# A change to a kernel

A Trainium2 kernel in raw Bass. Each change is traced through the code before it is run; then its result is given, and at the end why.

## The inputs

From the reference program:

~~~python
kernel_name = 'mk_decoder_postln_d1_seqx_r8_2e690f'
~~~

The reference program's inputs, by name, type and shape:

~~~text
x: float32 [16, 64, 512]
ctx_4096: float32 [16, 64, 512]
L0_xattn_Wq: float32 [1536, 512]
L0_xattn_Wk: float32 [384, 512]
L0_xattn_Wv: float32 [384, 512]
L0_xattn_Wo: float32 [512, 1536]
L0_ffn_w1q: float32 [1376, 128]
L0_ffn_a1: float32 [2, 512]
L0_ffn_b1: float32 [1376, 2]
L0_ffn_w3q: float32 [1376, 128]
L0_ffn_a3: float32 [2, 512]
L0_ffn_b3: float32 [1376, 2]
L0_ffn_w2q: float32 [512, 344]
L0_ffn_a2: float32 [2, 1376]
L0_ffn_b2: float32 [512, 2]
~~~

## The kernel

This version passes the check below. Parts that the changes do not touch are left out, as marked.

~~~python
from contextlib import ExitStack
import numpy as np
import concourse.bass as bass
from concourse import mybir
F32 = mybir.dt.float32
F32R = mybir.dt.float32r
I32 = mybir.dt.int32
ALU = mybir.AluOpType
ACT = mybir.ActivationFunctionType
AX = mybir.AxisListType
P = 128
B, S, D = 16, 64, 512
ROWS = B * S
NT = ROWS // P
HR = ROWS // 2
TH = NT // 2
KD = D // P
H, KV, HD = 16, 4, 96
G = H // KV
CH = G * HD // P
F = 1376
FQ = F // 4
FC = 3
FW = [128, 128, 96]
FQP = sum(FW)
NF = 4 * FC
# ... lines 27 to 32 left out
W = 512
# ... lines 34 to 53 left out
def decoder_layer(nc, xT, xN, ctxT, wqT, wkT, wvT, woT, w1T, w3T, w2T, a13, a2, bb, b2, fwd, inv, ctab, consts, out):
    ctx = ExitStack()
    with ctx:
        arena = ctx.enter_context(nc.sbuf_tensor("arena", [P, 212800 // 4], F32))
        base = nc.sbuf_base - 212800
        def at(name, offset, shape, dt=F32):
            return nc.alloc_sbuf_tensor_at(name, [P] + shape, dt, offset=base + offset)
        oROW, oSTG, oKC, oVB, oS, oU = 0, 16384, 24576, 57344, 81920, 114688
        rows = at("rows", oROW, [NT, D])
        stg = at("stg", oSTG, [4, W])
        KC = at("KC", oKC, [2, KV, ROWS])
# ... lines 65 to 67 left out
        X = at("X", oU, [KD, 2, HR])
# ... lines 69 to 81 left out
        WF = at("WF", oU + 83520, [4, D])
        CORR = at("CORR", oKC, [2, D + 8])
        REP = at("REP", oKC + 4160, [2, D + 8])
        E1 = at("E1", oKC + 8320, [2, D])
        E2 = at("E2", oKC + 12416, [D])
        TE = at("TE", oKC + 14464, [2, LAGS + 7])
# ... lines 88 to 100 stand in the diff
        A13S = at("A13S", oS + 27136, [KD, 96], F32R)
# ... lines 102 to 122 stand in the diff
        ngm = at("ngm", oC + 608, [2, 1])
        es6 = at("es6", oC + 640, [2, TOPK])
        ssum = at("ssum", oC + 704, [NT])
        rsum = at("rsum", oC + 736, [NT])
        nrs = at("nrs", oC + 768, [NT])
# ... lines 128 to 141 left out
        acc = [bank("acc0"), bank("acc1")]
        sc = [bank("sc0"), bank("sc1")]
        pt = [bank("pt0"), bank("pt1")]
        pv = [bank("pv0"), bank("pv1")]
        dftb = [sc[0], sc[1], pt[0], pt[1]]
        def sem(name):
            return ctx.enter_context(nc.semaphore(name))
        stage_in = [sem(f"stage_in{i}") for i in range(4)]
        hi_done, lo_done = sem("hi_done"), sem("lo_done")
        x_in = [sem("x_in0"), sem("x_in1")]
        rows_in, const_in, ctab_in = sem("rows_in"), sem("const_in"), sem("ctab_in")
        folded, xhi_done, xlo_done = sem("folded"), sem("xhi_done"), sem("xlo_done")
        dft_ps, x_copied, squared, odd_sum = sem("dft_ps"), sem("x_copied"), sem("squared"), sem("odd_sum")
        corr_ps, even_copied, corr_built, topped = sem("corr_ps"), sem("even_copied"), sem("corr_built"), sem("topped")
        lag_exps, lag_diff, wf_done = sem("lag_exps"), sem("lag_diff"), sem("wf_done")
        wt_ps, wthi_done, wtlo_done = sem("wt_ps"), sem("wthi_done"), sem("wtlo_done")
        wdft_ps, prods, ysum, yhi_done, ylo_done = sem("wdft_ps"), sem("prods"), sem("ysum"), sem("yhi_done"), sem("ylo_done")
        inv_ps, combined, normed_rows = sem("inv_ps"), sem("combined"), sem("normed_rows")
        x1_ps, x1hi_done, x1lo_done = sem("x1_ps"), sem("x1hi_done"), sem("x1lo_done")
# ... lines 161 to 167 stand in the diff
        othi_done, otlo_done = sem("othi_done"), sem("otlo_done")
        x2_ps, x2hi_done, x2lo_done, xft_done, xfhi_done, xflo_done = (
            sem("x2_ps"), sem("x2hi_done"), sem("x2lo_done"), sem("xft_done"), sem("xfhi_done"), sem("xflo_done"))
        ta_ps, tahi_done, talo_done = sem("ta_ps"), sem("tahi_done"), sem("talo_done")
        gu_ps, silu_done, h_done, hhi_done, hlo_done = (
            sem("gu_ps"), sem("silu_done"), sem("h_done"), sem("hhi_done"), sem("hlo_done"))
        fold_done, hfhi_done, hflo_done, a2_ps = sem("fold_done"), sem("hfhi_done"), sem("hflo_done"), sem("a2_ps")
        t2_ps, t2hi_done, t2lo_done = sem("t2_ps"), sem("t2hi_done"), sem("t2lo_done")
        w2_ps, w2_read, stored = sem("w2_ps"), sem("w2_read"), sem("stored")
        dch, pch = sem("dve_chain"), sem("pool_chain")
        def flat(t):
            return t.rearrange("p a b -> p (a b)")
        items = []
        index = {}
        def add(kind, n, src, hi, lo):
            index[(kind, n)] = len(items)
            items.append((kind, src, hi, lo))
        def add_flat(kind, dram, hi, lo, width, step=W):
            for n in range((width + step - 1) // step):
                a, b = n * step, min(width, (n + 1) * step)
                add(kind, n, dram[:, a:b], hi[:, a:b], lo[:, a:b])
        add_flat("fwd", flat(fwd), flat(DThi[:]), flat(DTlo[:]), KD * 256)
        add_flat("wk", flat(wkT), flat(WKhi[:]), flat(WKlo[:]), KD * KV * HD)
        for c in range(KD):
            add("cx0", c, ctxT[:, c, 0:HR], CXhi[:, c, :], CXlo[:, c, :])
        add_flat("wv", flat(wvT), flat(WVhi[:]), flat(WVlo[:]), KD * KV * HD)
        add_flat("inv", flat(inv), flat(IThi[:]), flat(ITlo[:]), KD * 256)
# ... lines 195 to 206 stand in the diff
                a, b = n * W, min(NW1, (n + 1) * W)
                add(f"w1{w}", n, dram[:, a:b], W1hi[:, w * NW1 + a:w * NW1 + b], W1lo[:, w * NW1 + a:w * NW1 + b])
# ... lines 209 to 222 stand in the diff
        groups += [("kc", 0, m) for m in range(CH)] + [("vc", 0, t) for t in range(TH)]
        groups += [("kc", 1, m) for m in range(CH)] + [("vc", 1, t) for t in range(TH)]
        groups += [("kx", 0, m) for m in range(CH)] + [("vx", 0, t) for t in range(TH)]
        groups += [("q", 0, m) for m in range(CH)]
# ... lines 227 to 239 stand in the diff
            act = g[0] in by_act
            return sum((x[0] in by_act) == act for x in groups[:gidx[g] + 1])
        def acc_bank(g):
            return acc[gidx[g] % 2]
        tuses = [("corr", t) for t in range(NT)] + [("wt", t) for t in range(TH)] + [("inv", t) for t in range(TH)]
# ... lines 245 to 254 left out
        def _(sp):
            def load(kind):
                for n in range(count[kind]):
                    i = index[(kind, n)]
                    if i >= 4:
                        sp.wait_ge(lo_done, i - 3)
                    src = items[i][1]
                    sp.dma_start(stg[0:src.shape[0], i % 4, 0:src.shape[1]], src).then_inc(stage_in[i % 4], 16)
# ... lines 263 to 273 left out
            def move_k(part, h):
                for m in range(CH):
                    kind = ("kx", "kc")[part]
                    sp.wait_ge(acc_act, evac_count((kind, h, m)))
                    sp.dma_start(KC[32 * m:32 * m + 32, part, 3, h * HR:(h + 1) * HR],
                                 KC[96:128, part, m, h * HR:(h + 1) * HR]).then_inc(k_moved, 16)
            def move_q(s, m):
                sp.wait_ge(acc_act, evac_count(("q", s, m)))
                sp.dma_start(QC[32 * m:32 * m + 32, s % 2, :, 3, :],
                             QC[96:128, s % 2, :, m, :]).then_inc(q_moved[s % 2], 16)
            move_k(1, 0)
            move_k(1, 1)
            load("wq0")
            move_k(0, 0)
            for m in range(CH):
# ... lines 289 to 318 stand in the diff
            sp.wait_ge(stored, 16 * NT)
        @block.tensor
        def _(_pe):
            pe = nc.tensor
            def mm3(o, lhs, rhs, first, last):
                pe.matmul(o, lhs[0], rhs[0], start=first, stop=False)
                pe.matmul(o, lhs[0], rhs[1], start=False, stop=False)
                return pe.matmul(o, lhs[1], rhs[0], start=False, stop=last)
            def spectrum(h, done):
                for m in range(4):
                    part, im = divmod(m, 2)
                    for k in range(2):
                        kk = 2 * part + k
                        ins = mm3(dftb[m][:], (DThi[:, kk, im * P:(im + 1) * P], DTlo[:, kk, im * P:(im + 1) * P]),
# ... lines 333 to 340 left out
            def correlate(t):
                h = t // TH
                ps = begin_tbank(("corr", t))
# ... lines 344 to 379 left out
            def begin_acc(g):
                n = gidx[g]
                if n >= 2:
                    prev = groups[n - 2]
                    pe.wait_ge(acc_act if prev[0] in by_act else acc_dve, evac_count(prev))
                return acc[n % 2]
            def keys(kind, h, m):
                ps = begin_acc((kind, h, m))
                ops = (CXhi, CXlo) if kind == "kc" else (Shi[:, h], Slo[:, h])
                for k in range(KD):
                    ins = mm3(ps[:], (WKhi[:, k, m * P:(m + 1) * P], WKlo[:, k, m * P:(m + 1) * P]),
                              (ops[0][:, k, :], ops[1][:, k, :]), k == 0, k == KD - 1)
                ins.then_inc(acc_full, 1)
            def values(kind, h, t):
                ps = begin_acc((kind, h, t))
                ops = (CXhi, CXlo) if kind == "vc" else (Shi[:, h], Slo[:, h])
                for k in range(KD):
                    ins = mm3(ps[:, 0:KV * HD], (ops[0][:, k, t * P:(t + 1) * P], ops[1][:, k, t * P:(t + 1) * P]),
                              (WVhi[:, k, :], WVlo[:, k, :]), k == 0, k == KD - 1)
                ins.then_inc(acc_full, 1)
            def queries(s, m):
                v, h = divmod(s, 2)
                ps = begin_acc(("q", s, m))
                pe.wait_ge(lo_done, last_item(f"wq{v}"))
                for k in range(KD):
# ... lines 405 to 418 stand in the diff
            spectrum(0, dft_ps)
            pe.wait_ge(xlo_done, 8)
            pe.wait_ge(squared, 4)
            pe.wait_ge(x_copied, 4)
# ... lines 423 to 427 left out
            pe.wait_ge(lo_done, last_item("cx0"))
# ... lines 429 to 461 left out
            def score(n):
# ... lines 463 to 471 left out
                for u in range(4):
# ... lines 473 to 475 left out
                    ins = pe.matmul(sc[n % 2][:, u * P:(u + 1) * P], q, KC[0:HD, :, v, b * S:(b + 1) * S],
                                    start=True, stop=True)
                ins.then_inc(scored, 1)
            def turn_probs(n):
# ... lines 480 to 482 left out
                for u in range(4):
                    ins = pe.transpose(pt[n % 2][:, u * P:(u + 1) * P], PX[:, n % 2, u, :], ident)
                ins.then_inc(pt_ps, 1)
            def attend(n):
# ... lines 487 to 489 left out
                if n == 0:
                    pe.wait_ge(x1lo_done, NT)
                    pe.wait_ge(acc_dve, evac_count(("vx", 1, TH - 1)))
                if n >= 2:
                    pe.wait_ge(ot_read, n - 1)
                for j in range(2):
                    b = 8 * h + 2 * i + j
# ... lines 497 to 547 stand in the diff
                ins.then_inc(a2_ps, 1)
            def down(t):
                h = t // TH
# ... lines 551 to 588 stand in the diff
            def hi(kind, wait=None):
                for n in range(count[kind]):
                    i = index[(kind, n)]
                    _, src, dst, _ = items[i]
                    act.wait_ge(stage_in[i % 4], 16 * (i // 4 + 1))
                    act.activation(dst, stg[0:src.shape[0], i % 4, 0:src.shape[1]], ACT.Copy).then_inc(hi_done, 1)
            def x_hi(h):
                for k in range(4):
                    act.wait_ge(folded, 4 * h + k + 1)
                    act.activation(Shi[:, h, k, :], FOLD[:, k, :], ACT.Copy).then_inc(xhi_done, 1)
# ... lines 599 to 694 left out
            def exp_scores(n):
                act.wait_ge(max_ready, n + 1)
                if n >= 2:
                    act.wait_ge(pt_ps, n - 1)
                for u in range(4):
                    ins = act.activation(PX[:, n % 2, u, :], sc[n % 2][:, u * P:(u + 1) * P], ACT.Exp,
# ... lines 701 to 744 stand in the diff
                    act.wait_ge(ta_ps, 1)
                act.activation(X2hi[:, :, (t % TH) * P:(t % TH + 1) * P],
# ... lines 747 to 795 stand in the diff
            chain = [0]
            def link(ins):
                chain[0] += 1
                ins.then_inc(pch, 1)
                pool.wait_ge(pch, chain[0])
            def lo(kind):
                for n in range(count[kind]):
# ... lines 803 to 810 stand in the diff
                    elif kind in ("bb", "b2"):
                        full = BS if kind == "bb" else B2S
                        a = n * W if kind == "bb" else 0
                        w = src.shape[1]
                        pool.tensor_tensor(full[32:64, a:a + w], raw[32:64, :], full[32:64, a:a + w],
                                           ALU.subtract).then_inc(lo_done, 1)
                    else:
                        w = 4 if kind == "a13" else 2
                        d = dhi.rearrange("p (a c) -> p a c", c=32)[:, :, w:2 * w]
                        r = raw.rearrange("p (a c) -> p a c", c=32)[:, :, w:2 * w]
                        pool.tensor_tensor(d, r, d, ALU.subtract).then_inc(lo_done, 1)
# ... lines 822 to 863 left out
            pool.wait_ge(acc_full, gidx[("vc", 0, TH - 1)] + 1)
# ... lines 865 to 868 left out
            product_sums(1)
            lo("wq0")
            lo("wo0")
            def normalise(n):
# ... lines 873 to 921 stand in the diff
            chain = [0]
            def link(ins):
                chain[0] += 1
                ins.then_inc(dch, 1)
# ... lines 926 to 933 left out
            def build_corr(t):
                ps = tbank(("corr", t))
# ... lines 936 to 998 left out
            def layernorm(n):
                t0 = (n % 2) * TH
                link(dve.tensor_scalar(ve[:], mv[:, t0:t0 + TH, 1], EPS, None, ALU.add))
                link(dve.tensor_scalar(y0[:].bitcast(I32), ve[:].bitcast(I32), -0.5, RSQRT_BITS, ALU.mult, ALU.add))
                for _ in range(3):
                    link(dve.tensor_tensor(y1[:], y0[:], y0[:], ALU.mult))
                    link(dve.tensor_tensor(y1[:], y1[:], ve[:], ALU.mult))
                    link(dve.tensor_scalar(y1[:], y1[:], -0.5, 1.5, ALU.mult, ALU.add))
                    link(dve.tensor_tensor(y0[:], y0[:], y1[:], ALU.mult))
                for j in range(TH):
                    t = t0 + j
                    dve.tensor_scalar(rows[:, t, :], rows[:, t, :], mv[:, t, 0:1], y0[:, j:j + 1],
                                      ALU.subtract, ALU.mult).then_inc(normed_rows, 1)
# ... lines 1012 to 1063 left out
            def row_max(n):
# ... lines 1065 to 1068 left out
                dve.tensor_scalar(nb[:, n % 2, :], mx[:, n % 2, :], -SCALE, None, ALU.mult).then_inc(max_ready, 1)
            def probs_out(n):
                dve.wait_ge(pt_ps, n + 1)
                if n >= 2:
                    dve.wait_ge(pv_ps, n - 1)
                dve.tensor_copy(PT[:, n % 2, :], pt[n % 2][:]).then_inc(pt_read, 1)
            def sum_recip(n):
                dve.wait_ge(exped, n + 1)
# ... lines 1077 to 1087 stand in the diff
                dve.tensor_tensor(r, acc_bank(("wo", s, t))[:], r, ALU.add).then_inc(acc_dve, 1)
# ... lines 1089 to 1161 stand in the diff
        return np_.ascontiguousarray(a.T.reshape(-1, P, a.shape[0]).transpose(1, 0, 2))
    x = np_.asarray(inp["x"]).reshape(ROWS, D)
    c = np_.asarray(inp["ctx_4096"]).reshape(ROWS, D)
    order = np_.concatenate([np_.concatenate([np_.arange(HD) + HD * m, 3 * HD + 32 * m + np_.arange(32)]) for m in range(CH)])
    wq = np_.asarray(inp["L0_xattn_Wq"]).reshape(KV, G * HD, D)[:, order]
    wk = np_.asarray(inp["L0_xattn_Wk"])[order]
    wv = np_.asarray(inp["L0_xattn_Wv"])
    wo = np_.asarray(inp["L0_xattn_Wo"]).T.reshape(KV, G * HD, D)[:, order]
# ... lines 1170 to 1180 left out
    w2 = np_.asarray(inp["L0_ffn_w2q"])
# ... lines 1182 to 1184 left out
    a1, a3, a2 = (np_.asarray(inp["L0_ffn_" + n]) for n in ("a1", "a3", "a2"))
# ... lines 1186 to 1216 left out
def kernel(**inputs):
# ... lines 1218 to 1221 left out
    for name, a in _kernel_inputs(np, inputs).items():
        a = np.ascontiguousarray(a)
        arrays[f"in_{name}"] = a
        args.append(nc.dram_tensor(f"in_{name}", a.shape, mybir.dt.from_np(a.dtype), kind="ExternalInput").ap())
    args.append(nc.dram_tensor("out_rows", (ROWS, D), F32, kind="ExternalOutput").ap())
# ... lines 1227 to 1229 left out
~~~

## The check

Each version is built for the chip and then run in the instruction-level simulator with its race detector on. The run must end, and the outputs must be finite and agree with the reference within bounds. A version can fail by a data race, a semaphore race, a deadlock, NaN or inf, wrong values, a read of memory that it has not written, or a refusal by the build. The simulator fills memory that was never written with NaN and refuses most reads of bytes that still belong to an earlier tile. The race detector takes semaphore waits and drains, with what follows from them, as order. Queue order serves between TensorE's matmuls and transposes, except in the row-tile case below; on another engine it does not order a compute instruction's write after an earlier compute instruction's read, whatever the distance. It also counts as data races, when nothing orders them, two engines on one PSUM bank and 32-partition quadrant, reads included; two matmuls from different row tiles of one tiling mode into one bank and quadrant; and two Pool instructions in which different Q7 cores both read or both write the same 16 partitions, the cores being counted from each operand's start partition. A wait on an engine's compute instruction covers its earlier compute instructions. Most reads of SBUF or PSUM bytes last written under another tensor's name are refused, padding included.

## Change 1, to the kernel above

~~~diff
--- before.py
+++ after.py
@@ -88,13 +88,13 @@
         QC = at("QC", oU, [2, 8, G, S])
         WQhi = at("WQhi", oU + 16384, [KD, G * HD], F32R)
         WQlo = at("WQlo", oU + 22528, [KD, G * HD], F32R)
-        WOhi = at("WOhi", oU + 28672, [CH, D], F32R)
-        WOlo = at("WOlo", oU + 34816, [CH, D], F32R)
-        OTF = at("OTF", oU + 40960, [2, G, HR])
-        OThi = at("OThi", oU + 57344, [2, CH, HR], F32R)
-        OTlo = at("OTlo", oU + 69632, [2, CH, HR], F32R)
-        PX = at("PX", oU + 81920, [2, 4, P])
-        PT = at("PT", oU + 86016, [2, W])
+        WOhi = at("WOhi", oU + 28672, [2, CH, D], F32R)
+        WOlo = at("WOlo", oU + 40960, [2, CH, D], F32R)
+        OTF = at("OTF", oU + 53248, [4, G, P])
+        OThi = at("OThi", oU + 61440, [4, CH, P], F32R)
+        OTlo = at("OTlo", oU + 67584, [4, CH, P], F32R)
+        PX = at("PX", oU + 73728, [2, 4, P])
+        PT = at("PT", oU + 77824, [2, W])
         W1hi = at("W1hi", oS, [2 * 4 * FQP], F32R)
         W1lo = at("W1lo", oS + 11264, [2 * 4 * FQP], F32R)
         A2S = at("A2S", oS + 22528, [NF, 96], F32R)
@@ -102,21 +102,21 @@
         B2S = at("B2S", oS + 28672, [D], F32R)
         BS = at("BS", oU + 16384, [2 * 4 * FQP], F32R)
         W2hi = at("W2hi", oU + 28672, [FC, D], F32R)
-        W2lo = at("W2lo", oU + 34816, [FC, D], F32R)
+        W2lo = at("W2lo", oU + 40960, [FC, D], F32R)
         X2hi = at("X2hi", oKC, [KD, HR], F32R)
         X2lo = at("X2lo", oKC + 8192, [KD, HR], F32R)
-        XFhi = at("XFhi", oKC + 16384, [HR], F32R)
-        XFlo = at("XFlo", oKC + 18432, [HR], F32R)
-        TS = at("TS", oKC + 20480, [HR], F32R)
-        T2S = at("T2S", oKC + 22528, [HR], F32R)
-        SG = at("SG", oKC + 24576, [2, HR])
-        HF = at("HF", oKC + 28672, [2, HR])
+        XFhi = at("XFhi", oKC + 16384, [2, HR], F32R)
+        XFlo = at("XFlo", oKC + 20480, [2, HR], F32R)
+        TS = at("TS", oKC + 24576, [2, HR], F32R)
+        T2S = at("T2S", oKC + 28672, [2, HR], F32R)
         Hb = at("Hb", oVB, [4, HR])
         HShi = at("HShi", oVB + 8192, [2, HR], F32R)
         HSlo = at("HSlo", oVB + 12288, [2, HR], F32R)
         XFt = at("XFt", oVB + 16384, [2, P])
-        HFhi = at("HFhi", oU, [FC, HR], F32R)
-        HFlo = at("HFlo", oU + 6144, [FC, HR], F32R)
+        HFhi = at("HFhi", oU, [2, FC, HR], F32R)
+        HFlo = at("HFlo", oU + 53248, [2, FC, HR], F32R)
+        SG = at("SG", oU + 81920, [2, HR])
+        HF = at("HF", oU + 86016, [2, HR])
         oC = oU + 91712
         cst = at("cst", oC, [P + 1])
         T8 = at("T8", oC + 544, [2, 8])
@@ -161,7 +161,7 @@
         acc_full, acc_act, acc_dve = sem("acc_full"), sem("acc_act"), sem("acc_dve")
         k_moved = sem("k_moved")
         q_moved = [sem("q_moved0"), sem("q_moved1")]
-        o_moved = [sem("o_moved0"), sem("o_moved1")]
+        o_moved = [sem(f"o_moved{i}") for i in range(4)]
         scored, max_ready, exped, recips, p_normed = (
             sem("scored"), sem("max_ready"), sem("exped"), sem("recips"), sem("p_normed"))
         pt_ps, pt_read, pv_ps, ot_read = sem("pt_ps"), sem("pt_read"), sem("pv_ps"), sem("ot_read")
@@ -195,12 +195,10 @@
         for c in range(KD):
             add("cx1", c, ctxT[:, c, HR:ROWS], CXhi[:, c, :], CXlo[:, c, :])
         add_flat("wq0", flat(wqT[0]), flat(WQhi[:]), flat(WQlo[:]), KD * G * HD)
-        add_flat("wo0", flat(woT[0]), flat(WOhi[:]), flat(WOlo[:]), CH * D)
-        for v in range(1, KV + 1):
-            if v < KV:
-                add_flat(f"wq{v}", flat(wqT[v]), flat(WQhi[:]), flat(WQlo[:]), KD * G * HD)
-            if v >= 2:
-                add_flat(f"wo{v - 1}", flat(woT[v - 1]), flat(WOhi[:]), flat(WOlo[:]), CH * D)
+        add_flat("wo0", flat(woT[0]), flat(WOhi[:, 0]), flat(WOlo[:, 0]), CH * D)
+        for v in range(1, KV):
+            add_flat(f"wq{v}", flat(wqT[v]), flat(WQhi[:]), flat(WQlo[:]), KD * G * HD)
+            add_flat(f"wo{v}", flat(woT[v]), flat(WOhi[:, v % 2]), flat(WOlo[:, v % 2]), CH * D)
         NW1 = 4 * FQP
         for w, dram in ((0, w1T), (1, w3T)):
             for n in range(3):
@@ -209,14 +207,18 @@
         add("a13", 0, flat(a13), flat(A13S[:]), None)
         for n in range(3):
             add("a2", n, flat(a2[:, 4 * n:4 * n + 4]), flat(A2S[:, 4 * n:4 * n + 4]), None)
+        add_flat("w2", flat(w2T), flat(W2hi[:]), flat(W2lo[:]), FC * D)
         add("b2", 0, b2, B2S[0:96], None)
         for n in range(6):
             a, b = n * W, min(2 * NW1, (n + 1) * W)
             add("bb", n, bb[:, a:b], BS[0:96, a:b], None)
-        add_flat("w2", flat(w2T), flat(W2hi[:]), flat(W2lo[:]), FC * D)
+        TURN_AT = {2: 4, 4: 5, 6: 6, 8: 7}
+        LORA_AT = 10
+        DOWN_AT = {NF + 4: 0, NF + 6: 1, NF + 8: 2, NF + 10: 3}
         count = {}
         for kind, n in index:
             count[kind] = count.get(kind, 0) + 1
+        FFN_AT = {28: ["w10"], 29: ["w11"], 30: ["a13", "a2"], 31: ["w2"], 32: ["b2", "bb"]}
         def last_item(kind):
             return index[(kind, count[kind] - 1)] + 1
         groups = []
@@ -227,13 +229,15 @@
         groups += [("kx", 1, m) for m in range(CH)] + [("vx", 1, t) for t in range(TH)]
         NS = 2 * KV
         NQ = NS * 4
-        WOLAG = 6
-        for it in range(NQ + WOLAG):
+        def projected(it):
+            s, i = divmod(it, 4)
+            quads = [[4 * s - 3, 4 * s - 2], [4 * s - 1], [], [4 * s]][i]
+            return [n for n in quads if 0 <= n < NQ]
+        for it in range(NQ + 2):
             s, i = divmod(it, 4)
             if i >= 1 and s + 1 < NS:
                 groups.append(("q", s + 1, i - 1))
-            if it >= WOLAG:
-                groups.append(("wo",) + divmod(it - WOLAG, 4))
+            groups += [("wo",) + divmod(n, 4) for n in projected(it)]
         gidx = {g: n for n, g in enumerate(groups)}
         by_act = {"kc", "kx", "q"}
         def evac_count(g):
@@ -289,30 +293,21 @@
                 move_q(0, m)
             load("wo0")
             move_k(0, 1)
-            for it in range(NQ + WOLAG):
+            for it in range(NQ + 1):
                 s, i = divmod(it, 4)
                 if i == 2 and s % 2 == 0 and s // 2 + 1 < KV:
                     load(f"wq{s // 2 + 1}")
-                if i == 1 and s % 2 == 1 and 1 <= s // 2 < KV:
-                    load(f"wo{s // 2}")
+                if i == 0 and s % 2 == 1 and s // 2 + 1 < KV:
+                    load(f"wo{s // 2 + 1}")
                 if i >= 1 and s + 1 < NS:
                     move_q(s + 1, i - 1)
-                if i == 1 and 1 <= s <= NS:
-                    sp.wait_ge(ot_read, 4 * s)
+                if it >= 1:
+                    n = it - 1
+                    sp.wait_ge(ot_read, n + 1)
                     for c in range(CH):
-                        sp.dma_start(OTF[96:128, (s - 1) % 2, c, :],
-                                     OTF[32 * c:32 * c + 32, (s - 1) % 2, 3, :]).then_inc(o_moved[(s - 1) % 2], 16)
-                if it == 31:
-                    load("w10")
-                if it == 32:
-                    load("w11")
-                if it == 33:
-                    load("a13")
-                    load("a2")
-                    load("b2")
-                if it == 34:
-                    load("bb")
-            load("w2")
+                        sp.dma_start(OTF[96:128, n % 4, c, :], OTF[32 * c:32 * c + 32, n % 4, 3, :]).then_inc(o_moved[n % 4], 16)
+                for kind in FFN_AT.get(it, ()):
+                    load(kind)
             for t in range(NT):
                 sp.wait_ge(normed_rows, 2 * NT + t + 1)
                 sp.dma_start(out[t * P:(t + 1) * P, :], rows[:, t, :]).then_inc(stored, 16)
@@ -405,14 +400,15 @@
                     ins = mm3(ps[:], (WQhi[:, k, m * P:(m + 1) * P], WQlo[:, k, m * P:(m + 1) * P]),
                               (Shi[:, h, k, :], Slo[:, h, k, :]), k == 0, k == KD - 1)
                 ins.then_inc(acc_full, 1)
-            def project_out(s, t):
+            def project_out(n):
+                s, t = divmod(n, 4)
                 v = s // 2
                 ps = begin_acc(("wo", s, t))
                 pe.wait_ge(lo_done, last_item(f"wo{v}"))
-                pe.wait_ge(otlo_done, s + 1)
+                pe.wait_ge(otlo_done, n + 1)
                 for c in range(CH):
-                    ins = mm3(ps[:], (OThi[:, s % 2, c, t * P:(t + 1) * P], OTlo[:, s % 2, c, t * P:(t + 1) * P]),
-                              (WOhi[:, c, :], WOlo[:, c, :]), c == 0, c == CH - 1)
+                    ins = mm3(ps[:], (OThi[:, n % 4, c, :], OTlo[:, n % 4, c, :]),
+                              (WOhi[:, v % 2, c, :], WOlo[:, v % 2, c, :]), c == 0, c == CH - 1)
                 ins.then_inc(acc_full, 1)
             pe.wait_ge(lo_done, last_item("fwd"))
             pe.wait_ge(xlo_done, 4)
@@ -497,51 +493,58 @@
                     ins = pe.matmul(pv[n % 2][0:HD, j * 256:(j + 1) * 256], VB[:, b, v * HD:(v + 1) * HD],
                                     PT[:, n % 2, j * 256:(j + 1) * 256], start=True, stop=True)
                 ins.then_inc(pv_ps, 1)
-            for it in range(NQ + WOLAG):
+            for it in range(NQ + 2):
                 s, i = divmod(it, 4)
+                wo = projected(it)
                 if it < NQ:
                     score(it)
                 if 1 <= it <= NQ:
                     turn_probs(it - 1)
                 if i >= 1 and s + 1 < NS:
                     queries(s + 1, i - 1)
+                elif wo:
+                    project_out(wo.pop(0))
                 if 1 <= it <= NQ:
                     attend(it - 1)
-                if it >= WOLAG:
-                    project_out(*divmod(it - WOLAG, 4))
+                for n in wo:
+                    project_out(n)
             def turn_rows2(t):
-                n = t
-                if n >= 2:
-                    pe.wait_ge(x2lo_done, n - 1)
-                    pe.wait_ge(xft_done, n - 1)
-                else:
-                    pe.wait_ge(acc_dve, evac_count(groups[-1]))
-                if t == TH:
-                    pe.wait_ge(w2_read, 0) if False else None
+                if t >= 2:
+                    pe.wait_ge(x2lo_done, t - 1)
+                    pe.wait_ge(xft_done, t - 1)
                 pe.wait_ge(normed_rows, NT + t + 1)
                 for k in range(KD):
                     ins = pe.transpose(pv[t % 2][:, k * P:(k + 1) * P], rows[:, t, k * P:(k + 1) * P], ident)
                 ins.then_inc(x2_ps, 1)
             def lora_down(h):
+                if h == 0:
+                    pe.wait_ge(acc_dve, evac_count(groups[-1]))
+                    pe.wait_ge(acc_dve, evac_count(groups[-2]))
                 pe.wait_ge(x2lo_done, TH * (h + 1))
                 for k in range(KD):
                     pe.matmul(acc[0][0:96, :], A13S[:, k, :], X2hi[:, k, :], start=k == 0, stop=False)
                     ins = pe.matmul(acc[0][0:96, :], A13S[:, k, :], X2lo[:, k, :], start=False, stop=k == KD - 1)
                 ins.then_inc(ta_ps, 1)
-            def gate_up(h, n):
+            def gate_up(g):
+                h, n = divmod(g, NF)
                 c, q = divmod(n, 4)
-                g = h * NF + n
                 m = FW[c]
+                if n == 0:
+                    pe.wait_ge(xflo_done, TH * (h + 1))
                 if g >= 2:
                     pe.wait_ge(h_done, g - 1)
                 for w, ps in ((0, sc[g % 2]), (1, pt[g % 2])):
                     o = w * NW1 + q * FQP + c * P
-                    mm3(ps[0:m, :], (W1hi[:, o:o + m], W1lo[:, o:o + m]), (XFhi[:], XFlo[:]), True, False)
-                    ins = pe.matmul(ps[0:m, :], BS[0:96, o:o + m], TS[0:96, :], start=False, stop=True)
+                    mm3(ps[0:m, :], (W1hi[:, o:o + m], W1lo[:, o:o + m]), (XFhi[:, h, :], XFlo[:, h, :]), True, False)
+                    if n == 0 and w == 0:
+                        pe.wait_ge(talo_done, h + 1)
+                    ins = pe.matmul(ps[0:m, :], BS[0:96, o:o + m], TS[0:96, h, :], start=False, stop=True)
                 ins.then_inc(gu_ps, 1)
-            def lora2_down(h, n):
+            def lora2_down(g):
+                h, n = divmod(g, NF)
                 m = FW[n // 4]
-                g = h * NF + n
+                if h == 1 and n == 0:
+                    pe.wait_ge(t2lo_done, 1)
                 pe.wait_ge(hlo_done, g + 1)
                 pe.matmul(acc[1][0:96, :], A2S[0:m, n, :], HShi[0:m, g % 2, :], start=n == 0, stop=False)
                 ins = pe.matmul(acc[1][0:96, :], A2S[0:m, n, :], HSlo[0:m, g % 2, :], start=False, stop=n == NF - 1)
@@ -551,38 +554,37 @@
                 if t % TH == 0:
                     pe.wait_ge(lo_done, last_item("w2"))
                     pe.wait_ge(hflo_done, FC * (h + 1))
-                    pe.wait_ge(t2lo_done, h + 1)
-                if t % TH < 2:
-                    pe.wait_ge(x2lo_done, min(NT, TH * (h + 2)))
-                    pe.wait_ge(xft_done, min(NT, TH * (h + 2)))
-                if t >= 2:
+                if t < 2:
+                    pe.wait_ge(x2lo_done, NT)
+                    pe.wait_ge(xft_done, NT)
+                else:
                     pe.wait_ge(w2_read, t - 1)
                 ps = pv[t % 2]
                 cols = slice((t % TH) * P, (t % TH + 1) * P)
                 for c in range(FC):
                     m = FW[c]
-                    mm3(ps[:], (HFhi[0:m, c, cols], HFlo[0:m, c, cols]), (W2hi[0:m, c, :], W2lo[0:m, c, :]), c == 0, False)
-                pe.matmul(ps[:], T2S[0:96, cols], B2S[0:96, :], start=False, stop=True).then_inc(w2_ps, 1)
+                    mm3(ps[:], (HFhi[0:m, h, c, cols], HFlo[0:m, h, c, cols]), (W2hi[0:m, c, :], W2lo[0:m, c, :]), c == 0, False)
+                if t % TH == 0:
+                    pe.wait_ge(t2lo_done, h + 1)
+                pe.matmul(ps[:], T2S[0:96, h, cols], B2S[0:96, :], start=False, stop=True).then_inc(w2_ps, 1)
             pe.wait_ge(lo_done, last_item("bb"))
             pe.wait_ge(ot_read, NQ)
             for t in range(TH):
                 turn_rows2(t)
-            for h in range(2):
-                lora_down(h)
-                pe.wait_ge(talo_done, h + 1)
-                pe.wait_ge(xflo_done, TH * (h + 1))
-                for n in range(NF + 2):
-                    if n < NF:
-                        gate_up(h, n)
-                    if n >= 2:
-                        if h == 1 and n == 2:
-                            pe.wait_ge(t2lo_done, 1)
-                        lora2_down(h, n - 2)
-                if h == 0:
-                    for t in range(TH, NT):
-                        turn_rows2(t)
-                for t in range(TH):
-                    down(h * TH + t)
+            lora_down(0)
+            for g in range(2 * NF + 2):
+                if g < 2 * NF:
+                    gate_up(g)
+                if g >= 2:
+                    lora2_down(g - 2)
+                if g in TURN_AT:
+                    turn_rows2(TURN_AT[g])
+                if g == LORA_AT:
+                    lora_down(1)
+                if g in DOWN_AT:
+                    down(DOWN_AT[g])
+            for t in range(TH, NT):
+                down(t)
         @block.scalar
         def _(_act):
             act = nc.scalar
@@ -701,44 +703,39 @@
                                          bias=nb[:, n % 2, u:u + 1], scale=SCALE, accum_out=sm[:, n % 2, u:u + 1])
                 ins.then_inc(exped, 1)
             def output_out(n):
-                s, i = divmod(n, 4)
                 act.wait_ge(pv_ps, n + 1)
-                if i == 0 and s >= 2:
-                    act.wait_ge(otlo_done, s - 1)
-                act.activation(OTF[0:HD, s % 2, :, 2 * i * S:(2 * i + 2) * S].rearrange("p g (b r) -> p b g r", r=S),
+                if n >= 4:
+                    act.wait_ge(otlo_done, n - 3)
+                act.activation(OTF[0:HD, n % 4, :, :].rearrange("p g (b r) -> p b g r", r=S),
                                pv[n % 2][0:HD, :].rearrange("p (b g r) -> p b g r", g=G, r=S), ACT.Copy).then_inc(ot_read, 1)
-            def output_hi(s):
-                act.wait_ge(o_moved[s % 2], 48 * (s // 2 + 1))
-                if s >= 2:
-                    act.wait_ge(acc_full, gidx[("wo", s - 2, TH - 1)] + 1)
-                act.activation(OThi[:, s % 2], OTF[:, s % 2, 0:CH], ACT.Copy).then_inc(othi_done, 1)
-            for it in range(NQ + WOLAG):
+            def output_hi(n):
+                act.wait_ge(o_moved[n % 4], 48 * (n // 4 + 1))
+                if n >= 4:
+                    act.wait_ge(acc_full, gidx[("wo",) + divmod(n - 4, 4)] + 1)
+                act.activation(OThi[:, n % 4], OTF[:, n % 4, 0:CH], ACT.Copy).then_inc(othi_done, 1)
+            for it in range(NQ + 2):
                 s, i = divmod(it, 4)
+                if it < NQ:
+                    exp_scores(it)
                 if i == 0 and s % 2 == 1 and s // 2 + 1 < KV:
                     act.wait_ge(acc_full, gidx[("q", s, CH - 1)] + 1)
                     hi(f"wq{s // 2 + 1}")
-                if it < NQ:
-                    exp_scores(it)
-                if i == 2 and s % 2 == 1 and 1 <= s // 2 < KV:
-                    act.wait_ge(acc_full, gidx[("wo", s - 2, TH - 1)] + 1)
-                    hi(f"wo{s // 2}")
-                if i == 2 and 1 <= s <= NS:
-                    output_hi(s - 1)
+                if it >= 2:
+                    output_hi(it - 2)
                 if i >= 1 and s + 1 < NS:
                     queries_out(s + 1, i - 1)
                 if 1 <= it <= NQ:
                     output_out(it - 1)
-                if it == 31:
+                if i == 2 and s % 2 == 1 and s // 2 + 1 < KV:
+                    v = s // 2 + 1
+                    if v >= 2:
+                        act.wait_ge(acc_full, gidx[("wo", 2 * (v - 2) + 1, TH - 1)] + 1)
+                    hi(f"wo{v}")
+                if it == 28:
                     act.wait_ge(acc_full, gidx[("q", NS - 1, CH - 1)] + 1)
-                    hi("w10")
-                if it == 32:
-                    hi("w11")
-                if it == 33:
-                    hi("a13")
-                    hi("a2")
-                    hi("b2")
-                if it == 34:
-                    hi("bb")
+                    act.wait_ge(acc_full, gidx[("wo", 2 * (KV - 2) + 1, TH - 1)] + 1)
+                for kind in FFN_AT.get(it, ()):
+                    hi(kind)
             def rows2_hi(t):
                 act.wait_ge(x2_ps, t + 1)
                 if t == TH:
@@ -747,49 +744,46 @@
                                pv[t % 2][:].rearrange("p (k r) -> p k r", k=KD), ACT.Copy).then_inc(x2hi_done, 1)
             def fold_hi(t):
                 act.wait_ge(xft_done, t + 1)
-                if t == TH:
-                    act.wait_ge(gu_ps, NF)
-                act.activation(XFhi[:, (t % TH) * P:(t % TH + 1) * P], XFt[:, t % 2, :], ACT.Copy).then_inc(xfhi_done, 1)
+                act.activation(XFhi[:, t // TH, (t % TH) * P:(t % TH + 1) * P], XFt[:, t % 2, :], ACT.Copy).then_inc(xfhi_done, 1)
+            def lora_out(h):
+                act.wait_ge(ta_ps, h + 1)
+                act.activation(TS[0:96, h, :], acc[0][0:96, :], ACT.Copy, scale=0.5).then_inc(tahi_done, 1)
+            def lora2_out(h):
+                act.wait_ge(a2_ps, NF * (h + 1))
+                act.activation(T2S[0:96, h, :], acc[1][0:96, :], ACT.Copy, scale=0.5).then_inc(t2hi_done, 1)
             act.wait_ge(acc_full, len(groups))
             act.wait_ge(scored, NQ)
-            hi("w2")
             for t in range(TH):
                 rows2_hi(t)
                 fold_hi(t)
-            for h in range(2):
-                act.wait_ge(ta_ps, h + 1)
-                if h == 1:
-                    act.wait_ge(gu_ps, NF)
-                act.activation(TS[0:96, :], acc[0][0:96, :], ACT.Copy, scale=0.5).then_inc(tahi_done, 1)
-                for n in range(NF + 1):
-                    g = h * NF + n
-                    if n < NF:
-                        m = FW[n // 4]
-                        act.wait_ge(gu_ps, g + 1)
-                        if g >= 2:
-                            act.wait_ge(h_done, g - 1)
-                        act.activation(SG[0:m, g % 2, :], sc[g % 2][0:m, :], ACT.Silu).then_inc(silu_done, 1)
-                    if n >= 1:
-                        m = FW[(n - 1) // 4]
-                        g -= 1
-                        act.wait_ge(h_done, g + 1)
-                        if g >= 2:
-                            act.wait_ge(a2_ps, g - 1)
-                        act.activation(HShi[0:m, g % 2, :], Hb[0:m, g % 4, :], ACT.Copy).then_inc(hhi_done, 1)
-                    if n >= 4 and n % 4 == 0 or n == NF:
-                        c = n // 4 - 1
-                        act.wait_ge(fold_done, h * NF + n)
-                        if h == 1:
-                            act.wait_ge(w2_ps, TH)
-                        act.activation(HFhi[0:FW[c], c, :], HF[0:FW[c], (h * FC + c) % 2, :], ACT.Copy).then_inc(hfhi_done, 1)
-                if h == 0:
-                    for t in range(TH, NT):
-                        rows2_hi(t)
-                        fold_hi(t)
-                act.wait_ge(a2_ps, NF * (h + 1))
-                if h == 1:
-                    act.wait_ge(w2_ps, TH)
-                act.activation(T2S[0:96, :], acc[1][0:96, :], ACT.Copy, scale=0.5).then_inc(t2hi_done, 1)
+            lora_out(0)
+            for g in range(2 * NF + 1):
+                if g < 2 * NF:
+                    m = FW[(g % NF) // 4]
+                    act.wait_ge(gu_ps, g + 1)
+                    if g >= 2:
+                        act.wait_ge(h_done, g - 1)
+                    act.activation(SG[0:m, g % 2, :], sc[g % 2][0:m, :], ACT.Silu).then_inc(silu_done, 1)
+                if g >= 1:
+                    p = g - 1
+                    m = FW[(p % NF) // 4]
+                    act.wait_ge(h_done, p + 1)
+                    if p >= 2:
+                        act.wait_ge(a2_ps, p - 1)
+                    act.activation(HShi[0:m, p % 2, :], Hb[0:m, p % 4, :], ACT.Copy).then_inc(hhi_done, 1)
+                if g >= 4 and g % 4 == 1 or g == 2 * NF:
+                    j = (g - 1) // 4 - (g != 2 * NF)
+                    m = FW[j % FC]
+                    act.wait_ge(fold_done, 4 * (j + 1))
+                    act.activation(HFhi[0:m, j // FC, j % FC, :], HF[0:m, j % 2, :], ACT.Copy).then_inc(hfhi_done, 1)
+                if g in TURN_AT:
+                    rows2_hi(TURN_AT[g])
+                    fold_hi(TURN_AT[g])
+                if g == LORA_AT:
+                    lora_out(1)
+                if g == NF + 1:
+                    lora2_out(0)
+            lora2_out(1)
         @block.gpsimd
         def _(_pool):
             pool = nc.gpsimd
@@ -803,8 +797,9 @@
                     i = index[(kind, n)]
                     _, src, dhi, dlo = items[i]
                     pool.wait_ge(hi_done, i + 1)
-                    if kind in ("b2", "bb", "w2"):
+                    if kind in ("b2", "bb"):
                         pool.wait_ge(lo_done, i)
+                        pool.wait_ge(p_normed, NQ)
                     raw = stg[:, i % 4, 0:src.shape[1]]
                     if dlo is not None:
                         pool.tensor_tensor(dlo, raw, dhi, ALU.subtract).then_inc(lo_done, 1)
@@ -873,49 +868,36 @@
                 pool.wait_ge(recips, n + 1)
                 pool.tensor_tensor(PX[:, n % 2], PX[:, n % 2], rc[:, n % 2, :].unsqueeze(2).to_broadcast([P, 4, P]),
                                    ALU.mult).then_inc(p_normed, 1)
-            for it in range(NQ + WOLAG):
+            for it in range(NQ + 2):
                 s, i = divmod(it, 4)
+                if it < NQ:
+                    normalise(it)
                 if i == 0 and s % 2 == 1 and s // 2 + 1 < KV:
                     lo(f"wq{s // 2 + 1}")
-                if it < NQ:
-                    normalise(it)
-                if i == 2 and s % 2 == 1 and 1 <= s // 2 < KV:
-                    lo(f"wo{s // 2}")
-                if it == 31:
-                    lo("w10")
-                if it == 32:
-                    lo("w11")
-                if it == 33:
-                    lo("a13")
-                    lo("a2")
-                    lo("b2")
-                if it == 34:
-                    lo("bb")
-            lo("w2")
+                if i == 2 and s % 2 == 1 and s // 2 + 1 < KV:
+                    lo(f"wo{s // 2 + 1}")
+                for kind in FFN_AT.get(it, ()):
+                    lo(kind)
             def fold_lo(t):
                 pool.wait_ge(xfhi_done, t + 1)
-                cols = slice((t % TH) * P, (t % TH + 1) * P)
-                pool.tensor_tensor(XFlo[:, cols], XFt[:, t % 2, :], XFhi[:, cols], ALU.subtract).then_inc(xflo_done, 1)
+                h, cols = t // TH, slice((t % TH) * P, (t % TH + 1) * P)
+                pool.tensor_tensor(XFlo[:, h, cols], XFt[:, t % 2, :], XFhi[:, h, cols], ALU.subtract).then_inc(xflo_done, 1)
+            pool.wait_ge(lo_done, last_item("bb"))
             for t in range(TH):
                 fold_lo(t)
-            for h in range(2):
-                for n in range(NF):
-                    c, q = divmod(n, 4)
-                    g = h * NF + n
-                    m = FW[c]
+            for g in range(2 * NF):
+                j, q = divmod(g, 4)
+                m = FW[j % FC]
+                if q >= 1:
                     pool.wait_ge(h_done, g + 1)
-                    dst = HF[0:m, (h * FC + c) % 2, :]
-                    if g >= 1:
-                        pool.wait_ge(fold_done, g)
-                    if q == 0:
-                        if h * FC + c >= 2:
-                            pool.wait_ge(hflo_done, h * FC + c - 1)
-                        pool.tensor_copy(dst, Hb[0:m, g % 4, :]).then_inc(fold_done, 1)
-                    else:
-                        pool.tensor_tensor(dst, dst, Hb[0:m, g % 4, :], ALU.add).then_inc(fold_done, 1)
-                if h == 0:
-                    for t in range(TH, NT):
-                        fold_lo(t)
+                    dst = HF[0:m, j % 2, :]
+                    if q == 1 and j >= 2:
+                        pool.wait_ge(hflo_done, j - 1)
+                    pool.wait_ge(fold_done, g if q > 1 else g - 1)
+                    prev = dst if q > 1 else Hb[0:m, (g - 1) % 4, :]
+                    pool.tensor_tensor(dst, prev, Hb[0:m, g % 4, :], ALU.add).then_inc(fold_done, 1 if q > 1 else 2)
+                if g in TURN_AT:
+                    fold_lo(TURN_AT[g])
         @block.vector
         def _(_dve):
             dve = nc.vector
@@ -1077,11 +1059,12 @@
                 if n >= 2:
                     dve.wait_ge(p_normed, n - 1)
                 dve.reciprocal(rc[:, n % 2, :], sm[:, n % 2, :]).then_inc(recips, 1)
-            def output_lo(s):
-                dve.wait_ge(othi_done, s + 1)
-                dve.tensor_tensor(OTlo[:, s % 2], OTF[:, s % 2, 0:CH], OThi[:, s % 2].bitcast(F32),
+            def output_lo(n):
+                dve.wait_ge(othi_done, n + 1)
+                dve.tensor_tensor(OTlo[:, n % 4], OTF[:, n % 4, 0:CH], OThi[:, n % 4].bitcast(F32),
                                   ALU.subtract).then_inc(otlo_done, 1)
-            def add_out(s, t):
+            def add_out(n):
+                s, t = divmod(n, 4)
                 h = s % 2
                 dve.wait_ge(acc_full, gidx[("wo", s, t)] + 1)
                 r = rows[:, h * TH + t, :]
@@ -1089,73 +1072,79 @@
                 if s >= NS - 2:
                     dve.wait_ge(acc_dve, evac_count(("wo", s, t)))
                     stats(h * TH + t)
-            for it in range(NQ + WOLAG):
-                s, i = divmod(it, 4)
+            for it in range(NQ + 2):
                 if it < NQ:
                     row_max(it)
                 if 1 <= it <= NQ:
                     probs_out(it - 1)
                 if it < NQ:
                     sum_recip(it)
-                if i == 2 and 1 <= s <= NS:
-                    output_lo(s - 1)
-                if it >= WOLAG:
-                    add_out(*divmod(it - WOLAG, 4))
-                if it == NQ + 4:
+                if it >= 2:
+                    output_lo(it - 2)
+                for n in projected(it):
+                    add_out(n)
+                if it == NQ - 2:
                     layernorm(2)
             def rows2_lo(t):
                 cols = slice((t % TH) * P, (t % TH + 1) * P)
-                dve.wait_ge(x2hi_done, t + 1)
-                ps = pv[t % 2][:].rearrange("p (k r) -> p k r", k=KD)
-                dve.tensor_tensor(X2lo[:, :, cols], ps, X2hi[:, :, cols].bitcast(F32), ALU.subtract).then_inc(x2lo_done, 1)
+                ps = pv[t % 2][:]
+                dve.wait_ge(x2_ps, t + 1)
                 if t >= 2:
                     dve.wait_ge(xflo_done, t - 1)
-                dve.tensor_reduce(XFt[:, t % 2, :], pv[t % 2][:].rearrange("p (k r) -> p r k", k=KD),
-                                  AX.X, ALU.add).then_inc(xft_done, 1)
+                dve.tensor_reduce(XFt[:, t % 2, :], ps.rearrange("p (k r) -> p r k", k=KD), AX.X, ALU.add).then_inc(xft_done, 1)
+                dve.wait_ge(x2hi_done, t + 1)
+                dve.tensor_tensor(X2lo[:, :, cols], ps.rearrange("p (k r) -> p k r", k=KD), X2hi[:, :, cols].bitcast(F32),
+                                  ALU.subtract).then_inc(x2lo_done, 1)
             def add_down(t):
                 dve.wait_ge(w2_ps, t + 1)
                 r = rows[:, t, :]
                 dve.tensor_tensor(r, pv[t % 2][:], r, ALU.add).then_inc(w2_read, 1)
                 dve.wait_ge(w2_read, t + 1)
                 stats(t)
+            def lora_lo(h):
+                dve.wait_ge(tahi_done, h + 1)
+                dve.scalar_tensor_tensor(out=TS[64:96, h, :], in0=acc[0][64:96, :], scalar=0.5, in1=TS[64:96, h, :].bitcast(F32),
+                                         op0=ALU.mult, op1=ALU.subtract).then_inc(talo_done, 1)
+            def lora2_lo(h):
+                dve.wait_ge(t2hi_done, h + 1)
+                dve.scalar_tensor_tensor(out=T2S[64:96, h, :], in0=acc[1][64:96, :], scalar=0.5, in1=T2S[64:96, h, :].bitcast(F32),
+                                         op0=ALU.mult, op1=ALU.subtract).then_inc(t2lo_done, 1)
             for t in range(TH):
                 rows2_lo(t)
-            for h in range(2):
-                dve.wait_ge(tahi_done, h + 1)
-                dve.scalar_tensor_tensor(out=TS[64:96, :], in0=acc[0][64:96, :], scalar=0.5,
-                                         in1=TS[64:96, :].bitcast(F32), op0=ALU.mult, op1=ALU.subtract).then_inc(talo_done, 1)
-                if h == 0:
-                    layernorm(3)
-                for n in range(NF + 1):
-                    g = h * NF + n
-                    if n < NF:
-                        m = FW[n // 4]
-                        dve.wait_ge(silu_done, g + 1)
-                        if g >= 4:
-                            dve.wait_ge(fold_done, g - 3)
-                            dve.wait_ge(hlo_done, g - 3)
-                        dve.tensor_tensor(Hb[0:m, g % 4, :], pt[g % 2][0:m, :], SG[0:m, g % 2, :], ALU.mult).then_inc(h_done, 1)
-                    if n >= 1:
-                        m = FW[(n - 1) // 4]
-                        g -= 1
-                        dve.wait_ge(hhi_done, g + 1)
-                        dve.tensor_tensor(HSlo[0:m, g % 2, :], Hb[0:m, g % 4, :], HShi[0:m, g % 2, :].bitcast(F32),
-                                          ALU.subtract).then_inc(hlo_done, 1)
-                    if n >= 4 and n % 4 == 0:
-                        c = n // 4 - 1
-                        dve.wait_ge(hfhi_done, h * FC + c + 1)
-                        dve.tensor_tensor(HFlo[0:FW[c], c, :], HF[0:FW[c], (h * FC + c) % 2, :],
-                                          HFhi[0:FW[c], c, :].bitcast(F32), ALU.subtract).then_inc(hflo_done, 1)
-                if h == 0:
-                    for t in range(TH, NT):
-                        rows2_lo(t)
-                dve.wait_ge(t2hi_done, h + 1)
-                dve.scalar_tensor_tensor(out=T2S[64:96, :], in0=acc[1][64:96, :], scalar=0.5,
-                                         in1=T2S[64:96, :].bitcast(F32), op0=ALU.mult, op1=ALU.subtract).then_inc(t2lo_done, 1)
-                if h == 1:
-                    layernorm(4)
-                for t in range(TH):
-                    add_down(h * TH + t)
+            lora_lo(0)
+            layernorm(3)
+            for g in range(2 * NF + 1):
+                if g < 2 * NF:
+                    m = FW[(g % NF) // 4]
+                    dve.wait_ge(silu_done, g + 1)
+                    if g >= 4:
+                        dve.wait_ge(fold_done, g - 3)
+                        dve.wait_ge(hlo_done, g - 3)
+                    dve.tensor_tensor(Hb[0:m, g % 4, :], pt[g % 2][0:m, :], SG[0:m, g % 2, :], ALU.mult).then_inc(h_done, 1)
+                if g >= 1:
+                    p = g - 1
+                    m = FW[(p % NF) // 4]
+                    dve.wait_ge(hhi_done, p + 1)
+                    dve.tensor_tensor(HSlo[0:m, p % 2, :], Hb[0:m, p % 4, :], HShi[0:m, p % 2, :].bitcast(F32),
+                                      ALU.subtract).then_inc(hlo_done, 1)
+                if g >= 4 and g % 4 == 1 or g == 2 * NF:
+                    j = (g - 1) // 4 - (g != 2 * NF)
+                    m = FW[j % FC]
+                    dve.wait_ge(hfhi_done, j + 1)
+                    dve.tensor_tensor(HFlo[0:m, j // FC, j % FC, :], HF[0:m, j % 2, :],
+                                      HFhi[0:m, j // FC, j % FC, :].bitcast(F32), ALU.subtract).then_inc(hflo_done, 1)
+                if g in TURN_AT:
+                    rows2_lo(TURN_AT[g])
+                if g == LORA_AT:
+                    lora_lo(1)
+                if g == NF + 1:
+                    lora2_lo(0)
+                if g in DOWN_AT:
+                    add_down(DOWN_AT[g])
+            lora2_lo(1)
+            layernorm(4)
+            for t in range(TH, NT):
+                add_down(t)
             layernorm(5)
 def _kernel_inputs(np_, inp):
     def t3(a):
~~~

### Trace

1. Hunks in order.
   - Layout: WOhi/WOlo get two slots; OTF/OThi/OTlo become four quad slots; PX, PT, SG, HF, HFlo, W2lo move; XF, TS, T2S, HFhi gain a half index.
   - o_moved becomes four semaphores.
   - Item order: wo slots; w2 moves before b2 and bb.
   - Tables TURN_AT, LORA_AT, DOWN_AT and FFN_AT appear, and `projected(it)` replaces WOLAG.
   - SP: loads are rescheduled, with one OTF move per quad.
   - PE: `project_out(n)`, one flat 26-step FFN loop, new or moved waits in lora_down, gate_up and down.
   - ACT: output_out/output_hi per quad, flat FFN loop.
   - Pool: normalise comes first, a p_normed wait is added for b2/bb, and the fold starts at q==1.
   - DVE: output_lo/add_out per quad, layernorm(2) at it 30, `rows2_lo` reordered, flat loop.

2. Layout in bytes from oU. QC 0-16384, WQ to 28672, WOhi 28672-40960, WOlo 40960-53248, OTF [4,4,128] to 61440, OThi to 67584, OTlo to 73728, PX to 77824, PT to 81920, SG to 86016, HF to 90112, below oC at 91712. HFlo takes 53248-65536, over OTF and part of OThi, which are dead by then. In KC, X2 ends at 16384, XFhi at 20480, XFlo at 24576, TS at 28672, T2S at 32768, an exact fit. No live pair overlaps among the printed names. The earlier owner of oU+40960..47104, where wo0's low part now lands, is in left-out lines, so nothing is claimed about it.

3. Does `projected` cover each quad once and late enough? it=3 gives [0]; it=4 gives [1,2]; it=5 gives [3]; it=7 gives [4]; it=8 gives [5,6]; it=31 gives [28]; it=32 gives [29,30]; it=33 gives [31]. Every n is at most it-2, and `output_lo(it - 2)` supplies otlo_done n+1. The group list puts q before wo, as PE does. Covered.

4. Could PE block before attend? At it=29 `project_out(27)` precedes attend(28) and needs otlo_done 28. That comes from output_lo(27) on DVE at it 29, behind probs_out(28) (pt_ps 29, already issued on PE) and sum_recip(29). ACT's output_hi(27) needs SP's move of n=27, gated by ot_read 28 from ACT's output_out(27), which follows attend(27). There is no cycle. At it=31 quad 28 needs otlo 29, made at DVE it 30.

5. Loader order. SP: wq1 at it 2, wo1 at 4, wq2 at 10, wo2 at 12. ACT and Pool: wq1 at 4, wo1 at 6, wq2 at 12, wo2 at 14. SP at it 4 stalls in wo1[1] until wq1[0] is low-split, which Pool does at it 4 after normalise(4), needing no SP move later than n=2. That move ran at SP it 3. The FFN kinds run w10, w11, a13, a2, w2, b2, bb on all three queues, matching the index order.

6. Slot reuse. hi("wo2") waits for acc_full of ("wo",1,3), quad 7, the last user of slot 0. hi("wo3") waits for quad 15. At it 28 ACT waits for q(7,2) and quad 23, which frees Shi/Slo, WQ and WO slot 0 for W1, BS and W2. OTF slot n%4 is guarded by otlo_done n-3; OThi by acc_full of quad n-4; OTlo follows othi_done, so that same wait holds for it.

7. Pool core mapping. b2/bb work on partitions 32:64, and both `lo_done, i` and `p_normed, NQ` order them after full-width instructions. `pool.wait_ge(lo_done, last_item("bb"))` orders fold_lo behind them.

8. layernorm(2) at it=30 needs the statistics of quads 24-27; quad 27 is added at it 29. The rows of half 1, still being added, are untouched.

9. Now `rows2_lo`. Removed is the leading `dve.wait_ge(x2hi_done, t + 1)` ahead of every pv access. The new order is `dve.wait_ge(x2_ps, t + 1)`, then for t>=2 xflo_done, then `dve.tensor_reduce(XFt[:, t % 2, :], ps.rearrange(...))`, and only after that the x2hi_done wait. ACT's `rows2_hi(t)` is `act.wait_ge(x2_ps, t + 1)` followed by an activation that reads `pv[t % 2][:]`. Is anything ordering those two reads?

10. At t=0: PE's turn_rows2(0) transposes into pv[0] and raises x2_ps to 1. ACT wakes and reads all of pv[0] over 128 partitions. DVE wakes on the same value and reads all of pv[0] for the reduce. ACT waits only for acc_full, scored and x2_ps before its read; xft_done is waited for in fold_hi, after it. DVE waits for x2hi_done only after the reduce. Neither read precedes the other through any semaphore. At t=2 xflo_done 1 covers quad 0's chain only, so the pair on pv[0] is again open; the same holds at TURN_AT steps 2, 4, 6 and 8.

11. Are two reads harmless? The Trainium skill's page on PSUM states that two different engines on one bank and 32-partition quadrant collide, a ScalarE read with a VectorE read included, and that the readers mostly get wrong data. The check counts this pair explicitly. The old wait on x2hi_done had separated them, so the suspicion stands.

12. Remaining places.
    - lora_lo waits for tahi_done before reading acc[0], and lora2_lo for t2hi_done, so those bank pairs are ordered.
    - add_down waits for w2_ps, and ACT does not touch pv then.
    - down(0) at g=16 waits for x2lo_done NT; turn 7 is at g=8, so this is met.
    - HF at g=5: fold_done 4 comes from the increments 2+1+1.
    - hflo for j=0 is at g=5, needing hfhi_done 1, which ACT issues at g=5.
    - Hb reuse at g=5 waits for fold_done 2, given by the first fold's increment of 2.

13. Weighing. The slot scheme, the quad projection and the flat loop trace without a cycle or a lost guard in the printed lines. The unordered ACT and DVE reads of pv[0] at the first rows2 tile exist on every schedule. The race detector is expected to report a PSUM bank conflict there first.

Verdict before the run: it fails with a data race (chance of passing: 4 in 100).

### Result

The version failed with a data race.

~~~text
PsumBankConflict: PSUM bank conflict (core 0): DVE READ(pv0) and the earlier Activation READ(pv0) both use PSUM bank 6, partitions 0-31, and nothing orders them: the earlier instruction is Activation instruction #371 and engine DVE is only synchronized with Activation instructions through #370.
Prior Instruction I-3637 : ACT Activation wait:S[x2_ps]>=1 out=[dt.float32r@X2hi_93_set:[[2048, 128], [512, 4], [1, 128]]] in=[dt.float32@pv0_set:[[512, 128], [1, 512]], 0, 1, 0] func=ActivationFunctionType.Copy  update:S[x2hi_done]++1
Current Instruction I-5236 : DVE TensorReduce wait:S[x2_ps]>=1 out=[dt.float32@XFt_102_set:[[256, 128], [1, 128]]] in=[dt.float32@pv0_set:[[512, 128], [1, 128], [128, 4]]] op=AluOpType.add axis=AxisListType.X  update:S[xft_done]++1
~~~

## Trying a fix

Steps 9 to 11 already found this. DVE I-5236, the reduce of `rows2_lo(0)`, reads `pv0` on `x2_ps` >= 1, as does Activation #371 (I-3637) from `rows2_hi(0)`; DVE is synchronised only through #370. The repair needs `x2hi_done` ahead of the first DVE read, for every `t`.

~~~diff
--- before.py
+++ after.py
@@ -1089,9 +1089,8 @@
                 cols = slice((t % TH) * P, (t % TH + 1) * P)
                 ps = pv[t % 2][:]
-                dve.wait_ge(x2_ps, t + 1)
+                dve.wait_ge(x2hi_done, t + 1)
                 if t >= 2:
                     dve.wait_ge(xflo_done, t - 1)
                 dve.tensor_reduce(XFt[:, t % 2, :], ps.rearrange("p (k r) -> p r k", k=KD), AX.X, ALU.add).then_inc(xft_done, 1)
-                dve.wait_ge(x2hi_done, t + 1)
                 dve.tensor_tensor(X2lo[:, :, cols], ps.rearrange("p (k r) -> p k r", k=KD), X2hi[:, :, cols].bitcast(F32),
                                   ALU.subtract).then_inc(x2lo_done, 1)
~~~

`x2hi_done` t+1 follows the ACT read of `pv[t % 2]`, and that read follows `x2_ps`, so both DVE reads come after the transposes and after ACT. `rows2_hi` waits for nothing that `rows2_lo` of the same tile makes, so no cycle appears. No count or address changes. The printed flat loop, bank pairs and slot guards trace clean; what remains is a second fault hidden behind the first, likely only where the moved buffers meet left-out names. Chance of passing: 86 in 100.

The patched version passed the check.

The run confirms that the bank conflict is gone and that it hid no second fault that the check finds; the patched version was not run on a chip. The patch cures the fault with the order it needs. It gives up one part of the change: the reduce can no longer start beside ACT's read of the same bank, and comes first only among DVE's own two reads. No other printed place needs the same mend.

## Why change 1 failed

The rule comes from the stated check, and the Trainium skill's page on PSUM agrees: two engines may not use one PSUM bank and 32-partition quadrant unordered, reads included. Before the change, `dve.wait_ge(x2hi_done, t + 1)` stood above both DVE reads of the bank and protected them.

A chip is exposed too: that page reports a ScalarE read with a VectorE read there raising `PSUM_COLLISION`, with mostly wrong data. This kernel on a chip: not run.

The trace in hindsight. Steps 9 and 10 decided it, and step 11 supplied the rule. The recount agrees on the buffer ends, the `projected` lists, quads 7, 15 and 23 for weight reuse, and 2+1+1 for `fold_done`. The patched version keeps the slot scheme, the quad projection and the flat loop, and it passed the check with them. Step 2 left open the earlier owner of the bytes under `WOlo`, in left-out lines; the pass settles that for the check only.

To carry over. When a wait on another engine's PSUM read is moved below a new or reordered read of the same bank, check whether that wait was what kept the two readers apart. Two reads released by the same producer semaphore can still collide on trn2.
